# A change to a kernel

A Trainium2 kernel in raw Bass. Each change is traced through the code before it is run; then its result is given, and at the end why.

## The inputs

The reference program's inputs, by name, type and shape:

~~~text
x: float32 [8192, 128]
adj: float32 [8192, 8192]
L0_gnn_W: float32 [128, 128]
L0_ffn_gate_w: float32 [128, 8]
L0_ffn_gate_b: float32 [8]
L0_ffn_W1: float32 [8, 128, 256]
L0_ffn_b1: float32 [8, 256]
L0_ffn_W2: float32 [8, 256, 128]
L0_ffn_b2: float32 [8, 128]
L1_gnn_weight: float32 [256, 128]
L1_gnn_bias: float32 [128]
L1_ffn_Wg: float32 [128, 8]
L1_ffn_bg: float32 [8]
L1_ffn_W1: float32 [8, 128, 256]
L1_ffn_b1: float32 [8, 256]
L1_ffn_W2: float32 [8, 256, 128]
L1_ffn_b2: float32 [8, 128]
~~~

## The kernel

This version passes the check below. Parts that the changes do not touch are left out, as marked.

~~~python
from contextlib import ExitStack
import numpy as np
import concourse.bass as bass
from concourse import mybir
F32 = mybir.dt.float32
F32R = mybir.dt.float32r
ALU = mybir.AluOpType
ACT = mybir.ActivationFunctionType
AX = mybir.AxisListType
P = 128
N = 8192
D = 128
E = 8
H = 256
TOPK = 2
PW = 1024
NP = N // PW
JB = N // P
TT = PW // P
CH = 512
CT = CH // P
NC = PW // CH
RING = 4
WT = 2 * E * H // PW
UNITS = NC * E
LEAD = 3
LN_EPS = 1e-5
ROW_TILES = NP * TT * 8
def schedule(product, experts, last_of_layer=False, lead=0):
    at = {}
    def put(pos, what):
        at.setdefault(pos, []).append(what)
    if experts:
        put(-1, ("acc",))
        put(2, ("own",))
        put(4, ("graph_out",))
        put(12, ("turn",))
        put(15, ("gate",))
        put(21, ("weights_turn",))
        for u in range(UNITS):
            put(23 + 2 * u, ("unit", u))
        end = 55 if last_of_layer else 57
        put(55, ("drain", UNITS - 2))
        put(end, ("drain", UNITS - 1))
        put(55 if last_of_layer else 59, ("add", NC - 1))
    if last_of_layer:
        for p in range(NP - 1):
            for half in range(NC):
                put(8 * p + 4 * half - 1 - (0 if p + half == 0 else 3), ("next", p, half))
        for half in range(NC):
            put(55, ("next", NP - 1, half))
    tiles = range(JB) if product else ()
    for pos in range(-LEAD - 4, JB + LEAD):
        if product and 0 <= pos < JB:
            yield ("tile", pos)
        for what in at.get(pos - lead, ()) if pos < JB - 1 or not product else ():
            yield what
        if product and pos == JB - 1:
            for late in range(pos - lead, JB):
                yield from at.get(late, ())
            return
class Steps:
    def __init__(self, eng, sem):
        self.eng, self.sem, self.done, self.shift = eng, sem, 0, None
    def loop(self, var, first, per, times):
        self.shift, self.start, self.per, self.times = (var - first) * per, self.done, per, times
    def end_loop(self):
        assert self.done == self.start + self.per, (self.done - self.start, self.per)
        self.done, self.shift = self.start + self.per * self.times, None
    def wait(self, ins):
        ins.then_inc(self.sem, 1)
        self.done += 1
        self.eng.wait_ge(self.sem, self.done if self.shift is None else self.shift + self.done)
def two_layers(nc, x, adj_rows, adj_cols, w_gnn0, w_gnn1_own, w_gnn1_agg, bias_gnn1, w_experts,
               b1, b2, w_gate, b_gate, ident_in, select_in, below_in, out):
    ctx = ExitStack()
    with ctx:
        def sb(name, shape, dt=F32):
            return ctx.enter_context(nc.sbuf_tensor(name, shape, dt))
        def sem(name):
            return ctx.enter_context(nc.semaphore(name))
        xs = sb("xs", [P, JB, D])
        y_hi = sb("y_hi", [P, JB, D], F32R)
        y_lo = sb("y_lo", [P, JB, D], F32R)
        raw = sb("raw", [P, RING, PW])
        a_hi = sb("a_hi", [P, RING, PW], F32R)
        a_lo = sb("a_lo", [P, RING, PW], F32R)
# ... lines 88 to 95 left out
        turn = sb("turn", [P, CT, D])
# ... lines 97 to 103 left out
        gate = sb("gate", [P, 2 * E])
# ... lines 105 to 112 left out
        below = sb("below", [P, E * E])
        sums = sb("sums", [P, TT, 8])
        d_is = sb("d_is", [P, JB])
        deg = sb("deg", [P, TT])
        stats = sb("stats", [P, TT, 6])
        mv = sb("mv", [P, TT, 2])
        rstd = sb("rstd", [P, TT])
        rscale = sb("rscale", [P, TT])
        pad = sb("pad", [P, 1])
        minus_half = sb("minus_half", [P, TT])
        lg = sb("lg", [P, TT, E])
        pr = sb("pr", [P, TT, E])
        top = sb("top", [P, TT])
        inv = sb("inv", [P, TT])
        rank = sb("rank", [P, TT, E])
# ... lines 128 to 132 left out
        cmp_gt = act[:, 0, :].rearrange("p (t a b) -> p t a b", t=TT, a=E)
        cmp_eq = act[:, 1, :].rearrange("p (t a b) -> p t a b", t=TT, a=E)
        acc = ctx.enter_context(nc.psum_tensor("acc", [P, NC, CH], F32))
        hid = ctx.enter_context(nc.psum_tensor("hid", [P, 2, CH], F32))
        cwb = ctx.enter_context(nc.psum_tensor("cwb", [P, CH], F32))
        yps = ctx.enter_context(nc.psum_tensor("yps", [P, CH], F32))
        mix = ctx.enter_context(nc.psum_tensor("mix", [P, NC, CH], F32))
# ... lines 140 to 144 left out
        row_sum_act = sem("row_sum_act")
        row_sum_dve = sem("row_sum_dve")
        w_hi_made = sem("w_hi_made")
        w_lo_made = sem("w_lo_made")
        a_hi_made = sem("a_hi_made")
        a_lo_made = sem("a_lo_made")
        a_used = sem("a_used")
        y_made = sem("y_made")
        y_hi_made = sem("y_hi_made")
        y_lo_made = sem("y_lo_made")
        acc_saved = sem("acc_saved")
        xn_made = sem("xn_made")
        xt_psum = sem("xt_psum")
# ... lines 158 to 164 left out
        exp_made = sem("exp_made")
# ... lines 166 to 172 left out
        g_hi_made = sem("g_hi_made")
        g_lo_made = sem("g_lo_made")
        y_done = sem("y_done")
        y_saved = sem("y_saved")
        out_psum = sem("out_psum")
        out_added = sem("out_added")
        dve_step = sem("dve_step")
        half_set = sem("half_set")
        deg_made = sem("deg_made")
        deg_rooted = sem("deg_rooted")
        next_var = sem("next_var")
        next_rstd = sem("next_rstd")
        token_var = sem("token_var")
        token_rstd = sem("token_rstd")
# ... lines 187 to 191 left out
        def turns(G, layer, again):
            return G * NC if layer == 0 else NC * NP + (G - NP) * 2 * NC + again * NC
        def tile_use(G, jb):
            return ROW_TILES // RING + WT // RING + (G * JB + jb) // RING if isinstance(G, int) \
                else G * (JB // RING) + (ROW_TILES + WT + jb) // RING
        def panel(t, G, layer, n=TT, first=0):
            if isinstance(G, int):
                a = (G - layer * NP) * TT + first
                return t[:, a:a + n]
            return t[:, bass.ds((G - layer * NP) * TT + first, n)]
        block = ctx.enter_context(nc.Block())
        @block.sync
        def _(sp):
            sp.dma_start(xs[:], x).then_inc(x_in, 16)
            for t, src in consts:
                sp.dma_start(t[:], src).then_inc(consts_in, 16)
            def row_tiles(r, first):
                for c in range(8):
                    if not (first and c < RING):
                        sp.wait_ge(row_sum_dve if c % 2 else row_sum_act, r * 4 + (c - RING) // 2 + 1)
                    src = adj_rows[r, c] if isinstance(r, int) else \
                        adj_rows[bass.ds(r, 1), c].rearrange("o p n -> (o p) n")
                    sp.dma_start(raw[:, c % RING], src).then_inc(landed[c % RING], 16)
            row_tiles(0, True)
            with sp.Fori(1, JB) as r:
                row_tiles(r, False)
            def weight_tiles(layer):
                for i in range(WT):
                    if layer == 0:
                        sp.wait_ge(row_sum_dve if i % 2 else row_sum_act, (ROW_TILES - RING + i) // 2 + 1)
                    else:
                        sp.wait_ge(a_lo_made, (NP + 1) * JB - RING + i + 1)
                    sp.dma_start(raw[:, i], w_experts[layer, i]).then_inc(landed[i], 16)
            def col_tiles(G, layer, skip=0):
                for jb in range(JB):
                    if jb >= skip:
                        sp.wait_ge(a_lo_made, G * JB + jb - RING + 1)
                    src = adj_cols[G - layer * NP, jb] if isinstance(G, int) else \
                        adj_cols[bass.ds(G - layer * NP, 1), jb].rearrange("o p n -> (o p) n")
                    sp.dma_start(raw[:, jb % RING], src).then_inc(landed[jb % RING], 16)
            weight_tiles(0)
            sp.wait_ge(w_lo_made, WT)
            col_tiles(0, 0, skip=RING)
            with sp.Fori(1, NP) as G:
                col_tiles(G, 0)
            col_tiles(NP, 1)
            weight_tiles(1)
            sp.wait_ge(w_lo_made, 2 * WT)
            with sp.Fori(NP + 1, 2 * NP) as G:
                col_tiles(G, 1)
            for p in range(NP):
                for c in range(NC):
                    sp.wait_ge(out_added, (NP + p) * NC + c + 1)
                    a = p * TT + c * CT
                    sp.dma_start(out[:, a:a + CT], xs[:, a:a + CT]).then_inc(stored, 16)
            sp.wait_ge(stored, 16 * NP * NC)
        @block.tensor
        def _(pe):
            def three(o, l_hi, l_lo, r_hi, r_lo, start, stop):
                pe.matmul(o, l_hi, r_hi, start=start, stop=False)
                pe.matmul(o, l_hi, r_lo, start=False, stop=False)
                return pe.matmul(o, l_lo, r_hi, start=False, stop=stop)
            def tile(G, layer, jb, first_panel):
                if jb == 0 and not (isinstance(G, int) and G == 0):
                    pe.wait_ge(acc_saved, G)
                if first_panel and jb % CT == 0:
                    pe.wait_ge(y_lo_made, layer * NP * NC + jb // CT + 1)
                pe.wait_ge(a_lo_made, G * JB + jb + 1)
                s = jb % RING
                for hi_or_lo, left in ((a_hi, y_hi), (a_lo, y_hi), (a_hi, y_lo)):
                    for c in range(NC):
                        mm = pe.matmul(acc[:, c], left[:, jb], hi_or_lo[:, s, c * CH:(c + 1) * CH],
                                       start=(jb == 0 and hi_or_lo is a_hi and left is y_hi),
                                       stop=(jb == JB - 1 and left is y_lo))
                mm.then_inc(a_used, 1)
            def turn_chunks(G, layer, again):
                pe.wait_ge(xn_made, turns(G, layer, again) // NC + 1 if isinstance(G, int) else
                           (G + 1 if layer == 0 else (G - NP) * 2 + (NP + again + 1)))
                for c in range(NC):
                    for t in range(CT):
                        mm = pe.transpose(mix[:, c, t * P:(t + 1) * P], xn[:, c * CT + t], ident[:])
                    mm.then_inc(xt_psum, 1)
            def graph_out(G, layer):
                pe.wait_ge(acc_saved, G + 1)
                if layer == 1:
                    pe.wait_ge(xt_lo_made, turns(G, layer, 0) + NC)
                for c in range(NC):
                    for t in range(CT):
                        o = mix[:, c, t * P:(t + 1) * P]
                        col = slice(t * P, (t + 1) * P)
                        if layer == 1:
                            pe.matmul(o, xt_hi[:, c, col], wg1_own_hi[:], start=True, stop=False)
                            pe.matmul(o, xt_hi[:, c, col], wg1_own_lo[:], start=False, stop=False)
                            pe.matmul(o, xt_lo[:, c, col], wg1_own_hi[:], start=False, stop=False)
                        mm = pe.matmul(o, acc_s[:, c, col], (wg1_agg if layer else wg0)[:],
                                       start=(layer == 0), stop=True)
                    mm.then_inc(graph_psum, 1)
            def gates(G, layer):
                pe.wait_ge(xt_lo_made, turns(G, layer, layer) + NC)
                ge = slice(layer * E, (layer + 1) * E)
                for c in range(NC):
                    for t in range(CT):
                        col = slice(t * P, (t + 1) * P)
                        mm = three(mix[:, c, t * E:(t + 1) * E], xt_hi[:, c, col], xt_lo[:, c, col],
                                   gate_hi[:, ge], gate_lo[:, ge], True, True)
                mm.then_inc(gate_psum, 1)
            def weights_turn(G):
                pe.wait_ge(cw_made, G + 1)
                for c in range(NC):
                    for t in range(CT):
                        mm = pe.transpose(mix[0:2 * E, c, t * P:(t + 1) * P],
                                          cw_pair[:, c * CT + t].bitcast(F32), ident[:])
                    mm.then_inc(cwt_psum, 1)
# ... lines 305 to 320 left out
            def add(G, c):
                pe.wait_ge(y_saved, G * NC + c + 1)
                for t in range(CT):
                    mm = pe.transpose(mix[:, c, t * P:(t + 1) * P], turn[:, t], ident[:])
                mm.then_inc(out_psum, 1)
            def unit(G, layer, u):
                c, e = divmod(u, E)
                if u == 0:
                    pe.wait_ge(cwt_made, (G + 1) * NC)
                if u > 0:
                    pe.wait_ge(scaled, (G * UNITS + u) * 2)
                pe.matmul(cwb[:], select_r[:, e:e + 1].broadcast_to([2 * E, P]), cw_t[:, c],
                          start=True, stop=True).then_inc(cwb_psum, 1)
                for half in range(2):
                    if u > 0:
                        pe.wait_ge(gelu_made, (G * UNITS + u - 1) * 2 + half + 1)
                    col = e * H + half * P
                    three(hid[:, half], w_hi[:, col // PW, col % PW:col % PW + P],
                          w_lo[:, col // PW, col % PW:col % PW + P], xt_hi[:, c], xt_lo[:, c],
                          True, True).then_inc(hid_psum, 1)
                if u == 0 and layer == 1:
                    pass
                if u >= 2:
                    second(G, layer, u - 2)
                if u == E + 2:
                    add(G, 0)
            def run(G, product, experts, layer, e_layer, first_panel=False, last=False):
                for what, *n in schedule(product, experts, last):
                    if what == "tile":
                        tile(G, layer, n[0], first_panel)
                    elif what == "own" and e_layer == 1:
                        turn_chunks(G - 1, 1, 0)
                    elif what == "graph_out":
                        graph_out(G - 1, e_layer)
                    elif what == "turn":
                        turn_chunks(G - 1, e_layer, e_layer)
                    elif what == "gate":
                        gates(G - 1, e_layer)
                    elif what == "weights_turn":
                        weights_turn(G - 1)
                    elif what == "unit":
                        unit(G - 1, e_layer, n[0])
                    elif what == "drain":
                        second(G - 1, e_layer, n[0])
                    elif what == "add":
                        add(G - 1, n[0])
# ... lines 367 to 376 left out
        def _(sc):
            def copy(o, i):
                return nc.scalar.activation(o, i, ACT.Copy)
            sc.wait_ge(consts_in, 16 * len(consts))
            copy(select_r[:], select[:])
            for full, hi, _ in splits:
                ins = copy(hi[:], full[:])
            ins.then_inc(consts_hi, 1)
            def next_y(count, p, layer, half):
                sc.wait_ge(y_made, count + 1)
                copy(panel(y_hi, p, layer, CT, half * CT), turn[:]).then_inc(y_hi_made, 1)
            def rows_of(p, first):
                for t in range(TT):
                    for c in range(0, 8, 2):
                        if t == 0 and c == 0 and not first:
                            sc.wait_ge(deg_made, p)
                        s = c % RING
                        sc.wait_ge(landed[s], (p * (TT * 8 // RING) + (t * 8 + c) // RING + 1) * 16)
                        nc.scalar.activation(raw[:, s], raw[:, s], ACT.Copy,
                                             accum_out=sums[:, t, c:c + 1]).then_inc(row_sum_act, 1)
                for half in range(NC):
                    next_y(p * NC + half, p, 0, half)
# ... lines 399 to 401 left out
            def weights(layer):
                for i in range(WT):
                    n = ROW_TILES // RING if layer == 0 else tile_use(NP + 1, 0)
                    sc.wait_ge(landed[i], (n + 1) * 16)
                    copy(w_hi[:, i], raw[:, i]).then_inc(w_hi_made, 1)
            def tile(G, jb, shift):
                s = jb % RING
                sc.wait_ge(landed[s], (tile_use(G, jb) + 1 + shift) * 16)
                if not (isinstance(G, int) and G == 0 and jb < RING):
                    sc.wait_ge(a_used, G * JB + jb - RING + 1)
                copy(a_hi[:, s], raw[:, s]).then_inc(a_hi_made, 1)
            def turned(G, layer, again):
                for c in range(NC):
                    sc.wait_ge(xt_psum, turns(G, layer, again) + c + 1)
                    copy(xt_hi[:, c], mix[:, c]).then_inc(xt_hi_made, 1)
            def unit(G, layer, u):
                for half in range(2):
                    v = (G * UNITS + u) * 2 + half
                    sc.wait_ge(hid_psum, v + 1)
                    if u > 0:
                        sc.wait_ge(g_lo_made, v - 1)
                    nc.scalar.activation(act[:, half], hid[:, half], ACT.Gelu,
                                         bias=eb1[:, layer, (u % E) * 2 + half:(u % E) * 2 + half + 1]
                                         ).then_inc(gelu_made, 1)
                for half in range(2):
                    v = (G * UNITS + u) * 2 + half
                    sc.wait_ge(scaled, v + 1)
                    if u >= 2:
                        sc.wait_ge(y_done, G * UNITS + u - 1)
                    copy(g_hi[:, (2 * u + half) % 4], act[:, half]).then_inc(g_hi_made, 1)
            def save_y(G, c):
                sc.wait_ge(y_done, G * UNITS + (c + 1) * E)
                if c > 0:
                    sc.wait_ge(out_psum, G * NC + c)
                copy(turn[:].rearrange("p t d -> p (t d)"), yps[:]).then_inc(y_saved, 1)
            def run(G, product, experts, layer, e_layer, last=False, shift=0):
                for what, *n in schedule(product, experts, last, LEAD if product else 0):
                    if what == "tile":
                        tile(G, n[0], shift)
                    elif what == "acc":
                        sc.wait_ge(a_used, G * JB)
                        copy(acc_s, acc[:]).then_inc(acc_saved, 1)
                    elif what == "own" and e_layer == 1:
                        turned(G - 1, 1, 0)
                    elif what == "turn":
                        turned(G - 1, e_layer, e_layer)
                    elif what == "gate" and e_layer == 0:
                        sc.wait_ge(logits_made, G)
                        nc.scalar.activation(pr[:], lg[:], ACT.Exp).then_inc(exp_made, 1)
                    elif what == "weights_turn":
                        for c in range(NC):
                            sc.wait_ge(cwt_psum, (G - 1) * NC + c + 1)
                            copy(cw_t[:, c], mix[0:2 * E, c]).then_inc(cwt_made, 1)
                    elif what == "unit":
                        unit(G - 1, e_layer, n[0])
                        if n[0] == E + 1:
                            save_y(G - 1, 0)
                    elif what == "drain" and n[0] == UNITS - 1:
                        save_y(G - 1, 1)
                    elif what == "next":
                        next_y(NP * NC + n[0] * NC + n[1], n[0] + NP, 1, n[1])
            weights(0)
            run(0, True, False, 0, 0)
            with sc.Fori(1, NP) as G:
                run(G, True, True, 0, 0)
            run(NP, True, True, 1, 0, last=True)
# ... lines 468 to 472 left out
        def _(pool):
            def root(t, n, made, done, count):
                pool.wait_ge(made, count + 1)
                nc.gpsimd.tensor_tensor(t[:, 0:n], t[:, 0:n], minus_half[:, 0:n], ALU.pow).then_inc(done, 1)
            def rows_of(p):
                root(deg, TT, deg_made, deg_rooted, p)
                for half in range(NC):
                    root(rstd, CT, next_var, next_rstd, p * NC + half)
            def unit(G, u):
                for half in range(2):
                    v = (G * UNITS + u) * 2 + half
                    pool.wait_ge(g_hi_made, v + 1)
                    s = (2 * u + half) % 4
                    nc.gpsimd.tensor_tensor(g_lo[:, s], act[:, half], g_hi[:, s].bitcast(F32),
                                            ALU.subtract).then_inc(g_lo_made, 1)
            def run(G, last=False):
                for what, *n in schedule(True, True, last, LEAD):
                    if what == "graph_out":
                        root(rstd, TT, token_var, token_rstd, G - 1)
                    elif what == "unit":
                        unit(G - 1, n[0])
                    elif what == "next":
                        root(rstd, CT, next_var, next_rstd, NP * NC + n[0] * NC + n[1])
            nc.gpsimd.memset(minus_half[:], -0.5).then_inc(half_set, 1)
            pool.wait_ge(half_set, 1)
            with pool.Fori(0, NP) as p:
                rows_of(p)
            with pool.Fori(1, NP) as G:
                run(G)
            run(NP, last=True)
            with pool.Fori(NP + 1, 2 * NP + 1) as G:
                run(G)
        @block.vector
        def _(ve):
            v = nc.vector
            steps = Steps(ve, dve_step)
            ve.wait_ge(consts_hi, 1)
            for full, hi, lo in splits:
                ins = v.tensor_tensor(lo[:], full[:], hi[:].bitcast(F32), ALU.subtract)
            ins.then_inc(consts_lo, 1)
            ve.wait_ge(x_in, 16)
            def moments(p, layer, first, n, var_sem, rstd_sem, count):
                v.memset(pad[:], 0.0)
                for t in range(n):
                    ins = v.bn_stats(stats[:, t], panel(xs, p, layer, 1, first + t).rearrange("p o d -> p (o d)"))
                steps.wait(ins)
                v.memset(pad[:], 0.0)
                for t in range(n):
                    ins = v.bn_aggr(mv[:, t], stats[:, t])
                steps.wait(ins)
                v.tensor_scalar(rstd[:, 0:n], mv[:, 0:n, 1], LN_EPS, None, ALU.add).then_inc(var_sem, 1)
                ve.wait_ge(rstd_sem, count + 1)
            def next_y(count, p, layer, half, scale):
                moments(p, layer, half * CT, CT, next_var, next_rstd, count)
                r = rstd
                if scale:
                    steps.wait(v.tensor_tensor(rscale[:, 0:CT], rstd[:, 0:CT],
                                               (d_is[:, half * CT + p * TT:half * CT + p * TT + CT] if isinstance(p, int)
                                                else d_is[:, bass.ds(p * TT + half * CT, CT)]), ALU.mult))
                    r = rscale
                for t in range(CT):
                    ins = v.tensor_scalar(turn[:, t], panel(xs, p, layer, 1, half * CT + t).rearrange("p o d -> p (o d)"),
                                          mv[:, t, 0:1], r[:, t:t + 1], ALU.subtract, ALU.mult)
                ins.then_inc(y_made, 1)
                ve.wait_ge(y_hi_made, count + 1)
                v.tensor_tensor(panel(y_lo, p, layer, CT, half * CT), turn[:],
                                panel(y_hi, p, layer, CT, half * CT).bitcast(F32),
                                ALU.subtract).then_inc(y_lo_made, 1)
                ve.wait_ge(y_lo_made, count + 1)
            def rows_of(p):
                for t in range(TT):
                    for c in range(1, 8, 2):
                        s = c % RING
                        ve.wait_ge(landed[s], (p * (TT * 8 // RING) + (t * 8 + c) // RING + 1) * 16)
                        v.tensor_reduce(sums[:, t, c:c + 1], raw[:, s], AX.X, ALU.add).then_inc(row_sum_dve, 1)
                ve.wait_ge(row_sum_act, (p + 1) * TT * 4)
                ve.wait_ge(row_sum_dve, (p + 1) * TT * 4)
                v.tensor_reduce(deg[:], sums[:], AX.X, ALU.add).then_inc(deg_made, 1)
                ve.wait_ge(deg_rooted, p + 1)
                scale = d_is[:, p * TT:(p + 1) * TT] if isinstance(p, int) else d_is[:, bass.ds(p * TT, TT)]
                steps.wait(v.tensor_copy(scale, deg[:]))
                for half in range(NC):
                    next_y(p * NC + half, p, 0, half, True)
# ... lines 556 to 561 left out
            def weights(layer):
                for i in range(WT):
                    ve.wait_ge(w_hi_made, layer * WT + i + 1)
                    v.tensor_tensor(w_lo[:, i], raw[:, i], w_hi[:, i].bitcast(F32),
                                    ALU.subtract).then_inc(w_lo_made, 1)
            def tile(G, jb):
                s = jb % RING
                ve.wait_ge(a_hi_made, G * JB + jb + 1)
                v.tensor_tensor(a_lo[:, s], raw[:, s], a_hi[:, s].bitcast(F32),
                                ALU.subtract).then_inc(a_lo_made, 1)
            def turned(G, layer, again):
                for c in range(NC):
                    ve.wait_ge(xt_hi_made, turns(G, layer, again) + c + 1)
                    v.tensor_tensor(xt_lo[:, c], mix[:, c], xt_hi[:, c].bitcast(F32),
                                    ALU.subtract).then_inc(xt_lo_made, 1)
            def graph_out(G, layer):
                for c in range(NC):
                    ve.wait_ge(graph_psum, G * NC + c + 1)
                    if layer == 0:
                        for t in range(CT):
                            xt = panel(xs, G, 0, 1, c * CT + t).rearrange("p o d -> p (o d)")
                            col = c * CT + t
                            ds = d_is[:, bass.ds(G * TT + col, 1)] if not isinstance(G, int) else \
                                d_is[:, G * TT + col:G * TT + col + 1]
                            ins = v.scalar_tensor_tensor(xt, mix[:, c, t * P:(t + 1) * P], ds, xt,
                                                         ALU.mult, ALU.add)
                    else:
                        xt = panel(xs, G, 1, CT, c * CT).rearrange("p t d -> p (t d)")
                        m = mix[:, c]
                        for t in range(CT):
                            ins = v.tensor_tensor(mix[:, c, t * P:(t + 1) * P], mix[:, c, t * P:(t + 1) * P],
                                                  bias1[:], ALU.add)
                        steps.wait(ins)
                        ins = v.scalar_tensor_tensor(xt, m, 0.0, xt, ALU.max, ALU.add)
                    steps.wait(ins)
                moments(G, layer, 0, TT, token_var, token_rstd, G)
                for t in range(TT):
                    ins = v.tensor_scalar(xn[:, t], panel(xs, G, layer, 1, t).rearrange("p o d -> p (o d)"),
                                          mv[:, t, 0:1], rstd[:, t:t + 1], ALU.subtract, ALU.mult)
                ins.then_inc(xn_made, 1)
            def gates(G, layer):
                ve.wait_ge(gate_psum, G + 1)
                ge = slice(layer * E, (layer + 1) * E)
                bg = gate_b[:, ge].unsqueeze(1).broadcast_to([P, CT, E])
                for c in range(NC):
                    ins = v.tensor_tensor(lg[:, c * CT:(c + 1) * CT],
                                          mix[:, c, 0:CT * E].rearrange("p (t e) -> p t e", e=E), bg, ALU.add)
                steps.wait(ins)
                score = lg
                if layer == 0:
                    steps.wait(v.tensor_reduce(top[:], lg[:], AX.X, ALU.max))
                    v.tensor_tensor(lg[:], lg[:], top[:].unsqueeze(2).broadcast_to([P, TT, E]),
                                    ALU.subtract).then_inc(logits_made, 1)
                    ve.wait_ge(exp_made, G + 1)
                    steps.wait(v.tensor_reduce(top[:], pr[:], AX.X, ALU.add))
                    steps.wait(v.reciprocal(inv[:], top[:]))
                    steps.wait(v.tensor_tensor(pr[:], pr[:], inv[:].unsqueeze(2).broadcast_to([P, TT, E]),
                                               ALU.mult))
                    score = pr
                other = score[:].unsqueeze(2).broadcast_to([P, TT, E, E])
                own = score[:].unsqueeze(3).broadcast_to([P, TT, E, E])
                v.tensor_tensor(cmp_gt, other, own, ALU.is_gt)
                steps.wait(v.tensor_tensor(cmp_eq, other, own, ALU.is_equal))
                eq = act[:, 1, :].rearrange("p (t n) -> p t n", t=TT)
                steps.wait(v.tensor_tensor(eq, eq, below[:].unsqueeze(1).broadcast_to([P, TT, E * E]),
                                           ALU.mult))
                steps.wait(v.tensor_tensor(act[:, 0], act[:, 0], act[:, 1], ALU.add))
                steps.wait(v.tensor_reduce(rank[:], cmp_gt, AX.X, ALU.add))
                if layer == 0:
                    ins = v.scalar_tensor_tensor(cw[:], rank[:], TOPK - 0.5, pr[:], ALU.is_lt, ALU.mult)
                else:
                    ins = v.tensor_scalar(cw[:], rank[:], TOPK - 0.5, None, ALU.is_lt)
                steps.wait(ins)
                steps.wait(v.tensor_copy(cw_pair[:, :, 0:E], cw[:]))
                v.tensor_tensor(cw_pair[:, :, E:2 * E], cw[:], cw_pair[:, :, 0:E].bitcast(F32),
                                ALU.subtract).then_inc(cw_made, 1)
            def unit(G, u):
                for half in range(2):
                    n = (G * UNITS + u) * 2 + half
                    if half == 0:
                        ve.wait_ge(cwb_psum, G * UNITS + u + 1)
                    ve.wait_ge(gelu_made, n + 1)
                    v.tensor_tensor(act[:, half], act[:, half], cwb[:], ALU.mult).then_inc(scaled, 1)
            def add(G, layer, c):
                ve.wait_ge(out_psum, G * NC + c + 1)
                xt = panel(xs, G, layer, CT, c * CT).rearrange("p t d -> p (t d)")
                v.tensor_tensor(xt, xt, mix[:, c], ALU.add).then_inc(out_added, 1)
            def run(G, product, experts, layer, e_layer, last=False):
                for what, *n in schedule(product, experts, last, LEAD if product else 0):
                    if what == "tile":
                        tile(G, n[0])
                    elif what == "acc" and e_layer == 1:
                        v.tensor_tensor(xn[:], panel(y_hi, G - 1, 1).bitcast(F32),
                                        panel(y_lo, G - 1, 1).bitcast(F32), ALU.add).then_inc(xn_made, 1)
                    elif what == "own" and e_layer == 1:
                        turned(G - 1, 1, 0)
                    elif what == "graph_out":
                        graph_out(G - 1, e_layer)
                    elif what == "turn":
                        turned(G - 1, e_layer, e_layer)
                    elif what == "gate":
                        gates(G - 1, e_layer)
                    elif what == "unit":
                        unit(G - 1, n[0])
                        if n[0] == E + 2:
                            add(G - 1, e_layer, 0)
                    elif what == "add":
                        add(G - 1, e_layer, n[0])
                    elif what == "next":
                        if n == [0, 0]:
                            ve.wait_ge(a_used, NP * JB)
                        if n[0] == NP - 1 and n[1] == 0:
                            ve.wait_ge(out_added, NP * NC)
                        next_y(NP * NC + n[0] * NC + n[1], n[0] + NP, 1, n[1], False)
            weights(0)
            run(0, True, False, 0, 0)
            def loop(first, layer, per):
                with ve.Fori(first, first + NP - 1) as G:
                    steps.loop(G, first, per, NP - 1)
                    run(G, True, True, layer, layer)
                    steps.end_loop()
            loop(1, 0, STEPS[0])
            run(NP, True, True, 1, 0, last=True)
            weights(1)
            loop(NP + 1, 1, STEPS[1])
            run(2 * NP, False, True, 1, 1)
STEPS = (15, 13)
def program(nc, shapes):
    args = [nc.dram_tensor("in_" + name, shape, F32, kind="ExternalInput").ap() for name, shape in shapes]
    out = nc.dram_tensor("out", (P, JB, D), F32, kind="ExternalOutput").ap()
    two_layers(nc, *args, out)
def kernel(x, adj, L0_gnn_W, L0_ffn_gate_w, L0_ffn_gate_b, L0_ffn_W1, L0_ffn_b1, L0_ffn_W2, L0_ffn_b2,
           L1_gnn_weight, L1_gnn_bias, L1_ffn_Wg, L1_ffn_bg, L1_ffn_W1, L1_ffn_b1, L1_ffn_W2, L1_ffn_b2):
    import concourse.bacc as bacc
    from concourse.bass_utils import run_bass_kernel_spmd
    def lay(a):
        return np.ascontiguousarray(a)
# ... lines 699 to 732 left out
~~~

## The check

Each version is built for the chip and then run in the instruction-level simulator with its race detector on. The run must end, and the outputs must be finite and agree with the reference within bounds. A version can fail by a data race, a semaphore race, a deadlock, NaN or inf, wrong values, a read of memory that it has not written, or a refusal by the build. The simulator fills memory that was never written with NaN and refuses most reads of bytes that still belong to an earlier tile.

## Change 1, to the kernel above

~~~diff
--- before.py
+++ after.py
@@ -26,6 +26,13 @@
 LEAD = 3
 LN_EPS = 1e-5
 ROW_TILES = NP * TT * 8
+def by_gpsimd(jb):
+    return jb < 24 and jb % 3 == 1
+PT = sum(by_gpsimd(jb) for jb in range(JB))
+def low_parts(G, jb):
+    mine = by_gpsimd(jb)
+    before = sum(by_gpsimd(j) == mine for j in range(jb + 1))
+    return mine, G * (PT if mine else JB - PT) + before
 def schedule(product, experts, last_of_layer=False, lead=0):
     at = {}
     def put(pos, what):
@@ -34,21 +41,25 @@
         put(-1, ("acc",))
         put(2, ("own",))
         put(4, ("graph_out",))
+        put(6, ("moments",))
+        put(9, ("normalise",))
         put(12, ("turn",))
-        put(15, ("gate",))
-        put(21, ("weights_turn",))
+        put(14, ("gate",))
+        put(16, ("softmax",))
+        put(17, ("rank",))
+        put(20, ("choose",))
+        put(22, ("weights_turn",))
         for u in range(UNITS):
             put(23 + 2 * u, ("unit", u))
-        end = 55 if last_of_layer else 57
         put(55, ("drain", UNITS - 2))
-        put(end, ("drain", UNITS - 1))
+        put(55 if last_of_layer else 57, ("drain", UNITS - 1))
         put(55 if last_of_layer else 59, ("add", NC - 1))
     if last_of_layer:
-        for p in range(NP - 1):
-            for half in range(NC):
-                put(8 * p + 4 * half - 1 - (0 if p + half == 0 else 3), ("next", p, half))
-        for half in range(NC):
-            put(55, ("next", NP - 1, half))
+        for i in range(NP * NC):
+            need = CT * i - 1
+            at_end = i >= (NP - 1) * NC
+            for n, before in ((1, 7), (2, 5), (3, 4)):
+                put(55 if at_end else max(need - before, -1), (f"next{n}", *divmod(i, NC)))
     tiles = range(JB) if product else ()
     for pos in range(-LEAD - 4, JB + LEAD):
         if product and 0 <= pos < JB:
@@ -117,7 +128,9 @@
         stats = sb("stats", [P, TT, 6])
         mv = sb("mv", [P, TT, 2])
         rstd = sb("rstd", [P, TT])
-        rscale = sb("rscale", [P, TT])
+        n_stats = sb("n_stats", [P, CT, 6])
+        n_mv = sb("n_mv", [P, CT, 2])
+        n_rstd = sb("n_rstd", [P, CT])
         pad = sb("pad", [P, 1])
         minus_half = sb("minus_half", [P, TT])
         lg = sb("lg", [P, TT, E])
@@ -148,6 +161,7 @@
         w_lo_made = sem("w_lo_made")
         a_hi_made = sem("a_hi_made")
         a_lo_made = sem("a_lo_made")
+        a_lo_pool = sem("a_lo_pool")
         a_used = sem("a_used")
         y_made = sem("y_made")
         y_hi_made = sem("y_hi_made")
@@ -176,6 +190,9 @@
         y_saved = sem("y_saved")
         out_psum = sem("out_psum")
         out_added = sem("out_added")
+        compared = sem("compared")
+        rank_made = sem("rank_made")
+        pool_step = sem("pool_step")
         dve_step = sem("dve_step")
         half_set = sem("half_set")
         deg_made = sem("deg_made")
@@ -199,6 +216,9 @@
                 a = (G - layer * NP) * TT + first
                 return t[:, a:a + n]
             return t[:, bass.ds((G - layer * NP) * TT + first, n)]
+        def wait_low(eng, G, jb):
+            mine, count = low_parts(G, jb)
+            eng.wait_ge(a_lo_pool if mine else a_lo_made, count)
         block = ctx.enter_context(nc.Block())
         @block.sync
         def _(sp):
@@ -220,12 +240,12 @@
                     if layer == 0:
                         sp.wait_ge(row_sum_dve if i % 2 else row_sum_act, (ROW_TILES - RING + i) // 2 + 1)
                     else:
-                        sp.wait_ge(a_lo_made, (NP + 1) * JB - RING + i + 1)
+                        wait_low(sp, NP, JB - RING + i)
                     sp.dma_start(raw[:, i], w_experts[layer, i]).then_inc(landed[i], 16)
             def col_tiles(G, layer, skip=0):
                 for jb in range(JB):
                     if jb >= skip:
-                        sp.wait_ge(a_lo_made, G * JB + jb - RING + 1)
+                        wait_low(sp, *((G, jb - RING) if jb >= RING else (G - 1, jb + JB - RING)))
                     src = adj_cols[G - layer * NP, jb] if isinstance(G, int) else \
                         adj_cols[bass.ds(G - layer * NP, 1), jb].rearrange("o p n -> (o p) n")
                     sp.dma_start(raw[:, jb % RING], src).then_inc(landed[jb % RING], 16)
@@ -256,7 +276,7 @@
                     pe.wait_ge(acc_saved, G)
                 if first_panel and jb % CT == 0:
                     pe.wait_ge(y_lo_made, layer * NP * NC + jb // CT + 1)
-                pe.wait_ge(a_lo_made, G * JB + jb + 1)
+                wait_low(pe, G, jb)
                 s = jb % RING
                 for hi_or_lo, left in ((a_hi, y_hi), (a_lo, y_hi), (a_hi, y_lo)):
                     for c in range(NC):
@@ -384,6 +404,8 @@
             ins.then_inc(consts_hi, 1)
             def next_y(count, p, layer, half):
                 sc.wait_ge(y_made, count + 1)
+                if isinstance(p, int) and p == NP and half == 0:
+                    sc.wait_ge(a_used, NP * JB)
                 copy(panel(y_hi, p, layer, CT, half * CT), turn[:]).then_inc(y_hi_made, 1)
             def rows_of(p, first):
                 for t in range(TT):
@@ -458,7 +480,7 @@
                             save_y(G - 1, 0)
                     elif what == "drain" and n[0] == UNITS - 1:
                         save_y(G - 1, 1)
-                    elif what == "next":
+                    elif what == "next2":
                         next_y(NP * NC + n[0] * NC + n[1], n[0] + NP, 1, n[1])
             weights(0)
             run(0, True, False, 0, 0)
@@ -477,7 +499,19 @@
             def rows_of(p):
                 root(deg, TT, deg_made, deg_rooted, p)
                 for half in range(NC):
-                    root(rstd, CT, next_var, next_rstd, p * NC + half)
+                    root(n_rstd, CT, next_var, next_rstd, p * NC + half)
+            def tile(G, jb):
+                s = jb % RING
+                pool.wait_ge(a_hi_made, G * JB + jb + 1)
+                nc.gpsimd.tensor_tensor(a_lo[:, s], raw[:, s], a_hi[:, s].bitcast(F32),
+                                        ALU.subtract).then_inc(a_lo_pool, 1)
+            def rank_of(G):
+                pool.wait_ge(compared, G + 1)
+                eq = act[:, 1, :].rearrange("p (t n) -> p t n", t=TT)
+                nc.gpsimd.tensor_tensor(eq, eq, below[:].unsqueeze(1).broadcast_to([P, TT, E * E]),
+                                        ALU.mult).then_inc(pool_step, 1)
+                pool.wait_ge(pool_step, G + 1)
+                nc.gpsimd.tensor_tensor(act[:, 0], act[:, 0], act[:, 1], ALU.add).then_inc(rank_made, 1)
             def unit(G, u):
                 for half in range(2):
                     v = (G * UNITS + u) * 2 + half
@@ -485,23 +519,29 @@
                     s = (2 * u + half) % 4
                     nc.gpsimd.tensor_tensor(g_lo[:, s], act[:, half], g_hi[:, s].bitcast(F32),
                                             ALU.subtract).then_inc(g_lo_made, 1)
-            def run(G, last=False):
-                for what, *n in schedule(True, True, last, LEAD):
-                    if what == "graph_out":
+            def run(G, e_layer, last=False, product=True, experts=True):
+                for what, *n in schedule(product, experts, last, LEAD if product else 0):
+                    if what == "tile" and by_gpsimd(n[0]):
+                        tile(G, n[0])
+                    elif what == "moments":
                         root(rstd, TT, token_var, token_rstd, G - 1)
+                    elif what == "rank":
+                        rank_of(G - 1)
                     elif what == "unit":
                         unit(G - 1, n[0])
-                    elif what == "next":
-                        root(rstd, CT, next_var, next_rstd, NP * NC + n[0] * NC + n[1])
+                    elif what == "next1":
+                        root(n_rstd, CT, next_var, next_rstd, NP * NC + n[0] * NC + n[1])
             nc.gpsimd.memset(minus_half[:], -0.5).then_inc(half_set, 1)
             pool.wait_ge(half_set, 1)
             with pool.Fori(0, NP) as p:
                 rows_of(p)
+            run(0, 0, experts=False)
             with pool.Fori(1, NP) as G:
-                run(G)
-            run(NP, last=True)
-            with pool.Fori(NP + 1, 2 * NP + 1) as G:
-                run(G)
+                run(G, 0)
+            run(NP, 0, last=True)
+            with pool.Fori(NP + 1, 2 * NP) as G:
+                run(G, 1)
+            run(2 * NP, 1, product=False)
         @block.vector
         def _(ve):
             v = nc.vector
@@ -511,34 +551,38 @@
                 ins = v.tensor_tensor(lo[:], full[:], hi[:].bitcast(F32), ALU.subtract)
             ins.then_inc(consts_lo, 1)
             ve.wait_ge(x_in, 16)
-            def moments(p, layer, first, n, var_sem, rstd_sem, count):
+            def moments(p, layer, first, n, st, m, r, var_sem):
                 v.memset(pad[:], 0.0)
                 for t in range(n):
-                    ins = v.bn_stats(stats[:, t], panel(xs, p, layer, 1, first + t).rearrange("p o d -> p (o d)"))
+                    ins = v.bn_stats(st[:, t], panel(xs, p, layer, 1, first + t).rearrange("p o d -> p (o d)"))
                 steps.wait(ins)
                 v.memset(pad[:], 0.0)
                 for t in range(n):
-                    ins = v.bn_aggr(mv[:, t], stats[:, t])
+                    ins = v.bn_aggr(m[:, t], st[:, t])
                 steps.wait(ins)
-                v.tensor_scalar(rstd[:, 0:n], mv[:, 0:n, 1], LN_EPS, None, ALU.add).then_inc(var_sem, 1)
-                ve.wait_ge(rstd_sem, count + 1)
-            def next_y(count, p, layer, half, scale):
-                moments(p, layer, half * CT, CT, next_var, next_rstd, count)
-                r = rstd
+                v.tensor_scalar(r[:, 0:n], m[:, 0:n, 1], LN_EPS, None, ALU.add).then_inc(var_sem, 1)
+            def next1(p, layer, half):
+                moments(p, layer, half * CT, CT, n_stats, n_mv, n_rstd, next_var)
+            def next2(count, p, layer, half, scale):
+                ve.wait_ge(next_rstd, count + 1)
                 if scale:
-                    steps.wait(v.tensor_tensor(rscale[:, 0:CT], rstd[:, 0:CT],
+                    steps.wait(v.tensor_tensor(n_rstd[:], n_rstd[:],
                                                (d_is[:, half * CT + p * TT:half * CT + p * TT + CT] if isinstance(p, int)
                                                 else d_is[:, bass.ds(p * TT + half * CT, CT)]), ALU.mult))
-                    r = rscale
                 for t in range(CT):
                     ins = v.tensor_scalar(turn[:, t], panel(xs, p, layer, 1, half * CT + t).rearrange("p o d -> p (o d)"),
-                                          mv[:, t, 0:1], r[:, t:t + 1], ALU.subtract, ALU.mult)
+                                          n_mv[:, t, 0:1], n_rstd[:, t:t + 1], ALU.subtract, ALU.mult)
                 ins.then_inc(y_made, 1)
+            def next3(count, p, layer, half):
                 ve.wait_ge(y_hi_made, count + 1)
                 v.tensor_tensor(panel(y_lo, p, layer, CT, half * CT), turn[:],
                                 panel(y_hi, p, layer, CT, half * CT).bitcast(F32),
                                 ALU.subtract).then_inc(y_lo_made, 1)
                 ve.wait_ge(y_lo_made, count + 1)
+            def next_y(count, p, layer, half, scale):
+                next1(p, layer, half)
+                next2(count, p, layer, half, scale)
+                next3(count, p, layer, half)
             def rows_of(p):
                 for t in range(TT):
                     for c in range(1, 8, 2):
@@ -594,7 +638,8 @@
                         steps.wait(ins)
                         ins = v.scalar_tensor_tensor(xt, m, 0.0, xt, ALU.max, ALU.add)
                     steps.wait(ins)
-                moments(G, layer, 0, TT, token_var, token_rstd, G)
+            def normalise(G, layer):
+                ve.wait_ge(token_rstd, G + 1)
                 for t in range(TT):
                     ins = v.tensor_scalar(xn[:, t], panel(xs, G, layer, 1, t).rearrange("p o d -> p (o d)"),
                                           mv[:, t, 0:1], rstd[:, t:t + 1], ALU.subtract, ALU.mult)
@@ -607,25 +652,23 @@
                     ins = v.tensor_tensor(lg[:, c * CT:(c + 1) * CT],
                                           mix[:, c, 0:CT * E].rearrange("p (t e) -> p t e", e=E), bg, ALU.add)
                 steps.wait(ins)
-                score = lg
                 if layer == 0:
                     steps.wait(v.tensor_reduce(top[:], lg[:], AX.X, ALU.max))
                     v.tensor_tensor(lg[:], lg[:], top[:].unsqueeze(2).broadcast_to([P, TT, E]),
                                     ALU.subtract).then_inc(logits_made, 1)
-                    ve.wait_ge(exp_made, G + 1)
-                    steps.wait(v.tensor_reduce(top[:], pr[:], AX.X, ALU.add))
-                    steps.wait(v.reciprocal(inv[:], top[:]))
-                    steps.wait(v.tensor_tensor(pr[:], pr[:], inv[:].unsqueeze(2).broadcast_to([P, TT, E]),
-                                               ALU.mult))
-                    score = pr
+            def compare(score):
                 other = score[:].unsqueeze(2).broadcast_to([P, TT, E, E])
                 own = score[:].unsqueeze(3).broadcast_to([P, TT, E, E])
-                v.tensor_tensor(cmp_gt, other, own, ALU.is_gt)
-                steps.wait(v.tensor_tensor(cmp_eq, other, own, ALU.is_equal))
-                eq = act[:, 1, :].rearrange("p (t n) -> p t n", t=TT)
-                steps.wait(v.tensor_tensor(eq, eq, below[:].unsqueeze(1).broadcast_to([P, TT, E * E]),
+                steps.wait(v.tensor_tensor(cmp_gt, other, own, ALU.is_gt))
+                v.tensor_tensor(cmp_eq, other, own, ALU.is_equal).then_inc(compared, 1)
+            def softmax(G):
+                ve.wait_ge(exp_made, G + 1)
+                steps.wait(v.tensor_reduce(top[:], pr[:], AX.X, ALU.add))
+                steps.wait(v.reciprocal(inv[:], top[:]))
+                steps.wait(v.tensor_tensor(pr[:], pr[:], inv[:].unsqueeze(2).broadcast_to([P, TT, E]),
                                            ALU.mult))
-                steps.wait(v.tensor_tensor(act[:, 0], act[:, 0], act[:, 1], ALU.add))
+            def choose(G, layer):
+                ve.wait_ge(rank_made, G + 1)
                 steps.wait(v.tensor_reduce(rank[:], cmp_gt, AX.X, ALU.add))
                 if layer == 0:
                     ins = v.scalar_tensor_tensor(cw[:], rank[:], TOPK - 0.5, pr[:], ALU.is_lt, ALU.mult)
@@ -649,7 +692,8 @@
             def run(G, product, experts, layer, e_layer, last=False):
                 for what, *n in schedule(product, experts, last, LEAD if product else 0):
                     if what == "tile":
-                        tile(G, n[0])
+                        if not by_gpsimd(n[0]):
+                            tile(G, n[0])
                     elif what == "acc" and e_layer == 1:
                         v.tensor_tensor(xn[:], panel(y_hi, G - 1, 1).bitcast(F32),
                                         panel(y_lo, G - 1, 1).bitcast(F32), ALU.add).then_inc(xn_made, 1)
@@ -659,20 +703,32 @@
                         graph_out(G - 1, e_layer)
                     elif what == "turn":
                         turned(G - 1, e_layer, e_layer)
+                    elif what == "moments":
+                        moments(G - 1, e_layer, 0, TT, stats, mv, rstd, token_var)
+                    elif what == "normalise":
+                        normalise(G - 1, e_layer)
                     elif what == "gate":
                         gates(G - 1, e_layer)
+                    elif what == "softmax":
+                        if e_layer == 0:
+                            softmax(G - 1)
+                        compare(lg if e_layer else pr)
+                    elif what == "choose":
+                        choose(G - 1, e_layer)
                     elif what == "unit":
                         unit(G - 1, n[0])
                         if n[0] == E + 2:
                             add(G - 1, e_layer, 0)
                     elif what == "add":
                         add(G - 1, e_layer, n[0])
-                    elif what == "next":
-                        if n == [0, 0]:
-                            ve.wait_ge(a_used, NP * JB)
+                    elif what == "next1":
                         if n[0] == NP - 1 and n[1] == 0:
                             ve.wait_ge(out_added, NP * NC)
-                        next_y(NP * NC + n[0] * NC + n[1], n[0] + NP, 1, n[1], False)
+                        next1(n[0] + NP, 1, n[1])
+                    elif what == "next2":
+                        next2(NP * NC + n[0] * NC + n[1], n[0] + NP, 1, n[1], False)
+                    elif what == "next3":
+                        next3(NP * NC + n[0] * NC + n[1], n[0] + NP, 1, n[1])
             weights(0)
             run(0, True, False, 0, 0)
             def loop(first, layer, per):
@@ -685,7 +741,7 @@
             weights(1)
             loop(NP + 1, 1, STEPS[1])
             run(2 * NP, False, True, 1, 1)
-STEPS = (15, 13)
+STEPS = (13, 11)
 def program(nc, shapes):
     args = [nc.dram_tensor("in_" + name, shape, F32, kind="ExternalInput").ap() for name, shape in shapes]
     out = nc.dram_tensor("out", (P, JB, D), F32, kind="ExternalOutput").ap()
~~~

### Trace

1. The diff, hunk by hunk.
- `by_gpsimd`, `PT`, `low_parts`: tiles are divided between two low-part producers.
- `schedule`: "gate" is split into pieces and moved; "next" becomes next1, next2, next3 at new positions.
- SBUF: `rscale` goes; `n_stats`, `n_mv`, `n_rstd` come.
- Semaphores `a_lo_pool`, `compared`, `rank_made`, `pool_step`; helper `wait_low`.
- SP and PE wait through `wait_low`.
- ACT: an `a_used` wait moves into `next_y`; "next2" calls it.
- Pool: `tile`, `rank_of`, roots on `n_rstd`, a run for G=0 and a final run without product.
- DVE: `moments`, `normalise`, `softmax`, `compare`, `choose`, `next1`, `next2`, `next3`; `STEPS = (13, 11)`.

2. Tile counts. `by_gpsimd` holds for 1,4,7,10,13,16,19,22, so PT=8 and DVE makes 56 per panel. For G=0, jb=1: pool count 1. For G=3, jb=22: 24+8=32. For jb=63: DVE count 3*56+56=224. The Pool runs are G=0, 1..7, 8, 9..15, which give tiles for all 16 panels; the run for 16 has `product=False`. The counts close. A slot of `a_lo` is rewritten only after `a_hi_made`, and ACT makes that copy after `a_used` for the slot's previous tile, so Pool's write inherits the same guard.

3. `raw` reuse. SP for jb<4 waits on panel G-1, tile 60+jb, a DVE tile. For jb=5 it waits on jb=1, count G*8+1 of `a_lo_pool`. Low parts follow the high copy, so both readers of that slot are finished. `weight_tiles(1)` waits on tiles 60..63 of panel NP, all DVE. Closed.

4. Do the `STEPS` constants match? Layer 0: graph_out 2, moments 2, gates 2, softmax 3, compare 1, choose 3, total 13. Layer 1: graph_out 4, moments 2, gates 1, compare 1, choose 3, total 11. Both match.

5. `rank_of` and the gate split. DVE orders `cmp_gt` by a step and signals `compared` from `cmp_eq`. Pool multiplies `eq`, waits `pool_step` (once per panel, G+1), adds and signals `rank_made`; `choose` waits for it. This self-wait is what the Trainium skill asks of dependent Pool instructions. ACT's next write of `act` is in unit 0, behind `hid_psum`, `cwt_made`, `cw_made` and so `choose`. Closed.

6. Could Pool's order deadlock? Rank at 17 is issued at pos 20, after tile 19. `compared` needs DVE at 16 (pos 19), which needs `exp_made` from ACT at 14 (pos 17), which needs PE's gates at 14. PE needs low tiles up to 14, already issued. The moments root is at pos 9, and DVE waits at 9 (pos 12). No cycle appears.

7. `n_rstd` flow. next1 writes it, Pool roots it after `next_var`, next2 waits `next_rstd`. next1(i+1) sits at 4i-4 and next3(i) at 4i-5, so a new set starts after the old set's use. The separate `rstd` keeps token moments apart. The new operands are SBUF tensors on engines that can access SBUF. Growth is 112 bytes per partition. Closed.

8. `turn` has more users: DVE next2 writes it, ACT copies it to `y_hi`, DVE next3 reads it; but ACT `save_y` also writes it and PE `add` transposes it. Do next2's new positions fall between the latter two in `run(NP, ..., last=True)`? need = 4i-1:
- i=0 and 1: all three at -1, in list order, one complete set then the next.
- i=2: 0, 2, 3.
- i=11: 36, 38, 39.
- i=12: need 47, so 40, 42, 43.
- i=13: 44, 46, 47.
- i=14, 15: at 55, after the last drain and add.
Unit 9 (E+1) is at 23+18=41, where ACT runs `save_y(G - 1, 0)`. Unit 10 (E+2) is at 43, where PE runs `add(G, 0)` and DVE waits `out_psum`. So next2 of i=12, at 42, lies between the save and the add. The removed formula put i=12 at 8*6-1-3=44, after that DVE wait.

9. What guards that write? DVE at pos 45 does tile 45 and then at[42]: `ve.wait_ge(next_rstd, count + 1)` followed by `v.tensor_scalar(turn[:, t], ...)`. `next_rstd` derives from next1 at 40, with no link to PE. Tile 45 waits `a_hi_made` for 45, which ACT issues after `save_y`, so ACT's write of `turn` plausibly comes first. But ACT's tile 45 waits only `a_used` through tile 41. PE's transposes come after tile 43, inside unit 10. PE's unit 10 also waits `gelu_made` for unit 9 and `scaled` for unit 9, and DVE scaled unit 9 at 41, before next2; none of these makes DVE wait for PE.

10. Is there some reverse order, next2 always after the transposes? The only signal from them is `out_psum`. DVE waits for it in `add` at 43, later than 42 in its own program. ACT waits for `out_psum` only in `save_y(…, 1)` at 55. And next2 is not ordered before the reads either: PE's `add` waits `y_saved`, raised by `save_y`. So PE reads `turn` while DVE may write it, unordered. If DVE comes first, PE transposes normalised rows in place of expert output.

11. Other `turn` edges. `save_y` at 41 against next3(11) at 39: ACT's unit 9 waits `scaled` for unit 9, issued by DVE after next3(11). Closed. i=14 at 55 follows DVE's add(1), which waits `out_psum`. Closed. Only i=12 is exposed.

12. The `a_used` wait moved to ACT. For p=NP, half 0, ACT waits NP*JB=512 before overwriting `y_hi`, and `y_lo` follows through `y_hi_made`. PE's tile 0 of panel 8 waits `y_lo_made` from position -1. Closed.

13. Weighing: counts, steps, roots and rank handoff hold. The fault is the unordered DVE write of `turn` (next2, i=12, position 42) against PE's transposes of `turn` (add at 43) in panel NP. It exists on every schedule as a missing order, and the detector should report it ahead of the wrong values it would cause. The forecast is a data race.

Verdict before the run: it fails with a data race (chance of passing: 4 in 100).

### Result

The version failed with a data race.

~~~text
RaceCondition: Single-core race (core 0)
WRITE(turn) without proper synchronization with prior op READ(turn) which is PE instruction #5396, but this WRITE is only synchronized with PE instructions through #5368.
Prior Instruction I-3575 :  PE Matmult wait:S[y_saved]>=15 out=[dt.float32@mix_set:[[1024, 128], [1, 128]]] in=[dt.float32@ident_set:[[128, 128], [1, 128]], dt.float32@turn_set:[[512, 128], [1, 128]]] start_tensor_calc=True stop_tensor_calc=True is_transpose=True tile_size=(128, 128) tile_position=(0, 0) 
Current Instruction I-10295 : DVE TensorScalarPtr wait:S[next_rstd]>=29 out=[dt.float32@turn_set:[[512, 128], [1, 128]]] in=[dt.float32@xs_set+6144:[[8192, 128], [1, 128]], dt.float32@n_mv_set:[[8, 128], [1, 1]], dt.float32@n_rstd_set:[[4, 128], [1, 1]]] op0=AluOpType.subtract reverse0=False op1=AluOpType.mult reverse1=False apply_transpose=False is_tensor_scalar_addr=False is_scalar_tensor_tensor=False is_tensor_tensor_scan=False negate_second_output=False 
~~~

## Trying a fix

Steps 8 to 10 found this fault. The PE read waits `y_saved`>=15, 7*2+0+1, `add(G, 0)` of panel 7. The DVE write waits `next_rstd`>=29, 16+12+1, and `xs` offset 6144 is row tile 48. So `next2` of i=12 must follow DVE's `out_psum` wait at 43.

~~~diff
--- before.py
+++ after.py
@@ -59,5 +59,5 @@
             need = CT * i - 1
             at_end = i >= (NP - 1) * NC
-            for n, before in ((1, 7), (2, 5), (3, 4)):
+            for n, before in ((1, 7), (2, 4), (3, 4)):
                 put(55 if at_end else max(need - before, -1), (f"next{n}", *divmod(i, NC)))
     tiles = range(JB) if product else ()
~~~

For i=12, `next2` moves to 43, listed after unit 10, so DVE's `out_psum` wait comes first. `next3` stays at 43 behind it, before `next1` of i=13 at 44. Every engine walks the same list, ACT's copy included, so no wait cycle appears; step counts and storage stay unchanged. i=11 is finished at 39, before `save_y`. The remaining risk is a race the first report hid, judged small. Chance of passing: 88 in 100.

The patched version passed the check.

The run confirms the new order; the patched version was not run on a chip. The patch cures the fault, without new waits, and gives up the one position between `next2` and `next3` for i=2 to 13. "So `next2` of i=12 must follow": completing every use of `turn` for i=12, `next3` included, before `save_y` would also do. "Every engine walks the same list": SP never calls `schedule`; PE, ACT, Pool and DVE do.

## Why change 1 failed

The deciding rule comes from the code: a write of `turn` must be ordered after the last read of its old contents, here by a wait that covers PE's transposes. Before the change the `out_psum` wait in DVE's own `add` supplied that order, since `next` came after it in the list. A run on the chip could go wrong too: the Trainium skill's architecture page says engines run in parallel, ordered only by semaphores, so `turn` could be overwritten while PE reads it.

The trace in hindsight. The forecast of a data race was right. Steps 8 to 10 decided it, and they hold. Step 11's "Only i=12 is exposed" fits the patched version, which passed.

Step 5 overstates one point: the Trainium skill's GPSIMD reference asks for the wait where a Pool instruction reads partitions that a different core wrote. Here both Pool instructions cover the same partitions of `act`, so each core reads what it wrote itself. The step totals 13 and 11, the 112 bytes and the tile counts 32 and 224 recount.

Step 12 rests partly on left-out lines: whether PE's run for panel 8 passes `first_panel` is not printed. The trace named no second fault, and the run of the patched version showed none.

To carry over. When a scheduled stage that writes a shared scratch buffer is moved earlier, compute its new position for every trip, and check that the write is still ordered after the buffer's last reader on another engine, by a wait that the writer's engine passes first, directly or through a chain over other engines.
